# A change to a kernel

A Trainium2 kernel in raw Bass. Each change is traced through the code before it is run; then its result is given, and at the end why.

## The inputs

The reference program's inputs, by name, type and shape:

~~~text
L0_attn_hidden_states: float32 [2, 512, 512]
L0_attn_in_proj_w: float32 [18560, 512]
L0_attn_conv_w: float32 [10240, 1, 4]
L0_attn_conv_b: float32 [10240]
L0_attn_dt_bias: float32 [128]
L0_attn_D: float32 [128]
L0_attn_norm_w: float32 [8192]
L0_attn_out_proj_w: float32 [512, 8192]
L0_ffn_w1: float32 [1376, 512]
L0_ffn_w3: float32 [1376, 512]
L0_ffn_w2: float32 [512, 1376]
L0_ffn_lora_A1: float32 [16, 512]
L0_ffn_lora_B1: float32 [1376, 16]
L0_ffn_lora_A3: float32 [16, 512]
L0_ffn_lora_B3: float32 [1376, 16]
L0_ffn_lora_A2: float32 [16, 1376]
L0_ffn_lora_B2: float32 [512, 16]
~~~

## The kernel

This version passes the check below. Parts that the changes do not touch are left out, as marked.

~~~python
import concourse.bass as bass
from concourse import mybir
from contextlib import ExitStack
P = 128
BATCH, SEQ, DM = 2, 512, 512
CHUNK = 128
NC = SEQ // CHUNK
KT = DM // P
NH, HD, NS, NG = 128, 64, 128, 8
INTER = NH * HD
GH = NH // NG
GC = GH * HD
CT = GC // P
NBLK = CT + 2
BLK_B, BLK_C = CT, CT + 1
# ... lines 16 to 18 left out
QUADS = GH // 4
# ... lines 20 to 24 left out
W_X, W_GATE, W_OUT = NBLK, 2 * KT, CT
# ... lines 26 to 30 left out
BATCH_SLICES = 1 + NG * UNIT_SLICES + FFN_SLICES
RAW = 4
STEP_BLOCKS = [[0, 1, 2], [3, 4, 5], [6, 7], [BLK_B, BLK_C]]
AHEAD = 3
XW_SLOT = [0, 1, 2, 0, 1, 2, 0, 1, 2, 1]
def slot_before(k):
    return max(j for j in range(-NBLK, k) if XW_SLOT[j] == XW_SLOT[k])
class Unit:
    def __init__(self, c, a=0, i=None):
        self.c, self.a, self.i = c, a, i
    def back(self, n=1):
        return Unit(self.c - n, self.a, self.i)
    def value(self, per_unit, k):
        if self.i is None:
            return per_unit * self.c + k
        return self.i * (per_unit * self.a) + (per_unit * self.c + k)
    @property
    def parity(self):
        return self.c % 2
def wait(eng, sem, value):
    if isinstance(value, int) and value <= 0:
        return
    eng.wait_ge(sem, value)
def build(nc, x_in, w_stream, dt_w, f_stream, params, head_rows, const_f, const_seg, out):
# ... lines 55 to 57 left out
    with ctx:
# ... lines 59 to 65 left out
        gw_h = sb("gw_h", [P, W_GATE, 512], f32r)
        gw_l = sb("gw_l", [P, W_GATE, 512], f32r)
        wo_h = sb("wo_h", [P, W_OUT, 512], f32r)
        wo_l = sb("wo_l", [P, W_OUT, 512], f32r)
# ... lines 70 to 77 left out
        dts = sb("dts", [P, 4 * NC + 1, NH])
        gs = sb("gs", [P, 2, 4 * NC + 1, GH])
        cpar = sb("cpar", [P, 2, NBLK * 5])
        nw = sb("nw", [P, 2, CT])
        cs_r = sb("cs_r", [P, 2, QUADS, 512], bf16)
        cs_l = sb("cs_l", [P, 2, QUADS, P], bf16)
# ... lines 84 to 87 left out
        pm = sb("pm", [P, QUADS, 4, CHUNK])
# ... lines 89 to 112 left out
        s_xhi, s_fhi, s_slice, s_turn = sem("s_xhi"), sem("s_fhi"), sem("s_slice"), sem("s_turn")
# ... lines 114 to 118 left out
        s_gs, s_exp, s_tap0, s_yhi = sem("s_gs"), sem("s_exp"), sem("s_tap0"), sem("s_yhi")
        s_silu, s_sg, s_xev, s_sq = sem("s_silu"), sem("s_sg"), sem("s_xev"), sem("s_sq")
# ... lines 121 to 136 left out
        N_SEG, N_TAP = NC * QUADS, NBLK * (TAPS - 1)
        N_XEV = NBLK - 1
# ... lines 139 to 142 left out
        def rings():
            xp, m = [], []
            for c in range(NC):
                xp += [("conv", k) for k in STEP_BLOCKS[c]] + [("gate", (c, 0)), ("gate", (c, 1))]
# ... lines 147 to 149 left out
                m += [("x", k) for k in STEP_BLOCKS[c] if k != BLK_C]
                m += [("st", (c, 0)), ("st", (c, 1))] if c + 1 < NC else []
            assert len(xp) % 2 == 0 and len(m) % 2 == 0
            return {what: n % 2 for n, what in enumerate(xp)}, {what: n % 2 for n, what in enumerate(m)}
        XP_BANK, M_BANK = rings()
        xp_bank = lambda kind, k: XP_BANK[kind, k]
# ... lines 156 to 169 stand in the diff
                for c in range(NC):
                    for kind, off, k in step_slices(c, ga < NG, ga > 0):
                        index[kind, ga + off, k] = n
                        n += 1
            assert n == 1 + NG * UNIT_SLICES
            return index
        INDEX = stream_index()
        def place(b, kind, unit, k):
            def at(g):
                if kind == "x" and k < AHEAD and g == 0:
                    return k if b == 0 else AHEAD + (b - 1) * BATCH_SLICES + INDEX["x", NG, k]
                return AHEAD + b * BATCH_SLICES + INDEX[kind, g, k]
            g = unit.c - b * NG
            if unit.i is None:
                return Unit(at(g))
            a1, a2, a3 = (at(g + unit.a * i) for i in (1, 2, 3))
            assert a3 - a2 == a2 - a1
            return Unit(a1 - (a2 - a1), a2 - a1, unit.i)
        def dt_place(b):
            return Unit(AHEAD + b * BATCH_SLICES)
        def ffn_place(b, k, o=None):
            base = AHEAD + 1 + b * BATCH_SLICES + NG * UNIT_SLICES
# ... lines 192 to 201 stand in the diff
                enter(i)
                for r in range(2):
                    for c in range(NC):
                        step(b, c, Unit(first + r, 2, i), Unit(first + r - 1, 2, i))
# ... lines 206 to 211 stand in the diff
            if c:
                return ub, c - 1
            return None if ub.i is None and ub.c == b * NG else (ub.back(), NC - 1)
        def turn(at):
            return Unit(at.c // RAW, at.a // RAW, at.i)
        def hidden_tiles(eng, b, step):
            for o in range(OT % 2 + 2):
                step(b, Unit(o))
            with eng.Fori(1, OT // 2) as i:
                for r in range(2):
                    step(b, Unit(OT % 2 + r, 2, i))
        def of_batch(b, o):
            return Unit(b * OT + o.c, o.a, o.i)
# ... lines 225 to 233 left out
        def _(sp):
            sp.dma_start(cf[:], const_f.rearrange("n p l -> p n l")).then_inc(s_const, 16)
            for n in range(3):
                sp.dma_start(pm[:, n, :, :], const_seg[n].rearrange("p (a l) -> p a l", a=4)).then_inc(s_const, 16)
            sp.dma_start(dts[:, R_D, :], head_rows[2:3, :].to_broadcast([P, NH])).then_inc(s_const, 16)
            def load_raw(at, src):
                wait(sp, s_slice, at.value(1, 1 - RAW))
                sp.dma_start(raw[:, at.c % RAW, :], src).then_inc(s_raw[at.c % RAW], 16)
            def group(b, unit):
                return Unit(unit.c - b * NG, unit.a, unit.i)
            def load_slice(b, kind, unit, k):
                row = {"x": 0, "gate": W_X, "out": W_X + W_GATE}[kind] + k
                load_raw(place(b, kind, unit, k), w_stream[group(b, unit).value(UNIT_SLICES, row)])
            def load_conv_par(b, unit):
                wait(sp, s_tap, unit.value(N_TAP, -N_TAP))
                sp.dma_start(cpar[:, unit.parity, :], params[group(b, unit).value(1, 0)][:, 0:NBLK * 5]).then_inc(s_par[unit.parity], 16)
            def load_norm_w(b, unit):
                wait(sp, s_omm, unit.value(NC, -NC))
                sp.dma_start(nw[:, unit.parity, :], params[group(b, unit).value(1, 0)][:, NBLK * 5:]).then_inc(s_nw[unit.parity], 16)
            def load_cs(b, unit, c):
                wait(sp, s_seg, unit.value(N_SEG, (c - 1) * QUADS))
                d, h0 = c % 2, group(b, unit).value(GH, 0)
                sp.dma_start(cs_r[0:3, d, :, :].rearrange("p q n -> p (q n)"),
                             css[b, :, c, bass.ds(h0, GH), :].rearrange("p h l -> p (h l)")).then_inc(s_cs[d], 16)
                for p in range(3):
                    sp.dma_start(cs_l[3 + 4 * p:7 + 4 * p, d, :, :],
                                 css[b, p, c, bass.ds(h0, GH), :].rearrange("(q j) l -> j q l", j=4)).then_inc(s_cs[d], 16)
            def step(b, c, ua, ub):
                if ub is not None and c + 1 < NC:
                    load_cs(b, ub, c + 1)
                if ua is not None and c + 1 == NC:
                    load_cs(b, ua, 0)
                    load_conv_par(b, Unit(ua.c + 1, ua.a, ua.i))
                if ua is not None and c == 1:
                    load_norm_w(b, ua)
                base = ua if ua is not None else Unit(ub.c + 1, ub.a, ub.i)
                for kind, off, k in step_slices(c, ua is not None, ub is not None):
                    load_slice(b, kind, Unit(base.c + off, base.a, base.i), k)
            def load_x(b):
                for j in range(NC):
                    sp.dma_start(xtok[:, 0, j, 0:DM], x_in[b, j * P:(j + 1) * P, :]).then_inc(s_xin, 16)
            for b in range(BATCH):
                wait(sp, s_ln, 4 * NC * b)
                load_x(b)
                for n in range(2):
                    sp.dma_start(yacc[:, n * NH:(n + 1) * NH], head_rows[n:n + 1, :].to_broadcast([P, NH])).then_inc(s_xin, 16)
                if b == 0:
                    for k in range(AHEAD):
                        load_slice(b, "x", Unit(0), k)
                    load_conv_par(b, Unit(0))
                load_raw(dt_place(b), dt_w)
                for p in range(3):
                    wait(sp, s_dtc, N_DTC * b + 6 + 2 * p)
# ... lines 287 to 293 stand in the diff
                def hidden(b, o):
                    for k in range(TILE_SLICES):
                        load_raw(ffn_place(b, k, o), f_stream[o.value(TILE_SLICES, 1 + k)])
                hidden_tiles(sp, b, hidden)
                load_raw(ffn_place(b, FFN_SLICES - 1), f_stream[FFN_SLICES - 1])
                for j in range(NC):
                    wait(sp, s_ln, NC * (4 * b + 3) + j + 1)
                    sp.dma_start(out[b, j * P:(j + 1) * P, :], acc[:, j, :]).then_inc(s_out, 16)
            sp.wait_ge(s_out, BATCH * N_OUT_DMA)
            sp.wait_ge(s_par[0], 16 * (BATCH * NG // 2 + 1))
        @block.gpsimd
        def _(pool):
# ... lines 306 to 313 left out
            def low(at, hi, lo, s_high, count):
                wait(pool, s_high, count)
                pool.tensor_tensor(lo, raw[:, at.c % RAW, :], hi.bitcast(fp32), ALU.subtract).then_inc(s_slice, 1)
            def split_slice(b, kind, unit, k):
                at = place(b, kind, unit, k)
                if kind == "x":
                    wait(pool, s_xblk, unit.value(NBLK, slot_before(k) + 1))
                    split(at, xw_h[:, XW_SLOT[k], :], xw_l[:, XW_SLOT[k], :], s_xhi, unit.value(NBLK, k + 1))
                elif kind == "gate":
                    low(at, gw_h[:, k, :], gw_l[:, k, :], s_ghi, unit.value(W_GATE, k + 1))
                else:
                    if k == 0:
                        scale(b, unit, 0)
                    if k + 1 < W_OUT:
                        scale(b, unit, k + 1)
                    low(at, wo_h[:, k, :], wo_l[:, k, :], s_ohi, unit.value(W_OUT, k + 1))
            def scale(b, unit, k):
                at = place(b, "out", unit, k)
                if k == 0:
                    wait(pool, s_nw[unit.parity], Unit(unit.c // 2, unit.a // 2, unit.i).value(16, 16))
                wait(pool, s_raw[at.c % RAW], turn(at).value(16, 16))
                src = raw[:, at.c % RAW, :]
                pool.tensor_tensor(src, src, nw[:, unit.parity, k:k + 1].to_broadcast([P, 512]), ALU.mult).then_inc(s_scaled, 1)
# ... lines 337 to 345 left out
            def decayed(u, c):
                wait(pool, s_xdt, u.value(NC, c + 1))
                wait(pool, s_smm, u.value(2 * (NC - 1), 2 * c))
                pool.tensor_tensor(by_head(xdec[:]), by_head(xdt[:]), heads(gs[:, u.parity, R_DEC + c, :]),
                                   ALU.mult).then_inc(s_xdec, 1)
            def step(b, c, ua, ub):
                lag = lagging(b, c, ub)
                if lag:
                    rstd(*lag)
                if ub is not None and c + 1 < NC:
                    decayed(ub, c)
                base = ua if ua is not None else Unit(ub.c + 1, ub.a, ub.i)
                for kind, off, k in step_slices(c, ua is not None, ub is not None):
                    split_slice(b, kind, Unit(base.c + off, base.a, base.i), k)
# ... lines 360 to 366 left out
            for b in range(BATCH):
                wait(pool, s_out, N_OUT_DMA * b)
                pool.memset(acc[:], 0.0).then_inc(s_zero, 1)
                if b == 0:
                    for k in range(AHEAD):
                        split_slice(b, "x", Unit(0), k)
# ... lines 373 to 379 stand in the diff
                wait(pool, s_omm, (b + 1) * NG * NC)
                split(ffn_place(b, 0), gw_h[:, 4, :], gw_l[:, 4, :], s_fhi, N_FHI * b + 2)
                def hidden(b, o):
# ... lines 383 to 393 left out
        def _(act):
            def conv_first_tap(u, k, n):
                d = u.parity
                wait(act, s_xblk, u.value(NBLK, k + 1))
                if k == 0:
                    wait(act, s_par[d], Unit(u.c // 2, u.a // 2, u.i).value(16, 16))
                free_conv_slot(act, u, k, n)
                act.activation(conv[:, n, :], XP[xp_bank("conv", k)][:], ACT.Identity, bias=cpar[:, d, 5 * k + 4:5 * k + 5],
                               scale=cpar[:, d, 5 * k + 3:5 * k + 4]).then_inc(s_tap0, 1)
            def free_conv_slot(eng, u, k, n):
                c = step_of(k)
                prev = [kk for kk in STEP_BLOCKS[c - 1][n:n + 1] if kk < CT] if c else []
                if prev:
                    wait(eng, s_xtr, u.value(N_XEV, prev[0] + 1))
                elif c == 0 and n < 2:
                    wait(eng, s_silu, u.value(NBLK, -(2 - n) + 1))
                elif c == 0:
                    wait(eng, s_xtr, u.value(N_XEV, STEP_BLOCKS[1][2] + 1 - N_XEV))
            def conv_silu(u, k, n):
                wait(act, s_tap, u.value(N_TAP, 3 * k + 3))
                if k < CT:
                    dst = conv[:, n, :]
                elif k == BLK_B:
                    wait(act, s_cbm, u.value(1, 0))
                    wait(act, s_xtr, u.value(N_XEV, 0))
                    dst = b_ch[:]
                else:
                    dst = c_ch[:, u.parity, :]
                act.activation(dst, conv[:, n, :], ACT.Silu).then_inc(s_silu, 1)
            def keep_tokens(u, k):
                wait(act, s_xtr, u.value(N_XEV, k + 1))
                src = MB[m_bank("x", k)][:]
                if k < CT:
                    if k == 0:
                        wait(act, s_yin, u.value(NC, -NC))
                    act.copy(xtok[:, u.parity, :, k * P:(k + 1) * P], src.rearrange("p (c n) -> p c n", c=NC)).then_inc(s_xev, 1)
                else:
                    wait(act, s_smm, u.value(2 * (NC - 1), 0))
                    act.copy(b_tok[:], src).then_inc(s_xev, 1)
            def decay(u, c, q):
                wait(act, s_seg, u.value(N_SEG, c * QUADS + q + 1))
                wait(act, s_ymm, u.value(2 * NC, 2 * (c - 1) + q // 2 + 1))
                act.activation(pm[:, q, :, :], SG[q % 2][:].rearrange("p (j l) -> p j l", j=4), ACT.Exp).then_inc(s_exp, 1)
            def gate(u, c, h):
                wait(act, s_gmm, u.value(2 * NC, 2 * c + h + 1))
                wait(act, s_yg, u.value(2 * NC, 2 * (c - 1) + h + 1))
                wait(act, s_sq, u.value(2 * NC, 2 * (c - 1) + h + 1))
                act.activation(sg[:, h * HALF:(h + 1) * HALF], XP[xp_bank("gate", (c, h))][:], ACT.Silu).then_inc(s_sg, 1)
            def y_high(u, c, h):
                wait(act, s_ytr, u.value(2 * NC, 2 * c + h + 1))
                wait(act, s_omm, u.value(NC, c))
                act.copy(yT_h[:, 4 * h:4 * h + 4, :], MB[m_bank("y", (c, h))][:].rearrange("p (k n) -> p k n", k=4)).then_inc(s_yhi, 1)
            def squares(u, c, h):
                wait(act, s_yg, u.value(2 * NC, 2 * c + h + 1))
                wait(act, s_rst, u.value(3 * NC, 3 * (c - 1) + 1))
                act.activation(sg[:, h * HALF:(h + 1) * HALF], yacc[:, h * HALF:(h + 1) * HALF], ACT.Square, accum_out=ssq[:, h:h + 1]).then_inc(s_sq, 1)
            def weights_high(at, dst, s_high):
                wait(act, s_raw[at.c % RAW], turn(at).value(16, 16))
                act.copy(dst, raw[:, at.c % RAW, :]).then_inc(s_high, 1)
            def out_high(b, u, k):
                if k == 0:
                    wait(act, s_omm, u.value(NC, 0))
                wait(act, s_scaled, u.value(W_OUT, k + 1))
                act.copy(wo_h[:, k, :], raw[:, place(b, "out", u, k).c % RAW, :]).then_inc(s_ohi, 1)
            def gate_high(b, u, k):
# ... lines 459 to 471 stand in the diff
                    conv_first_tap(ua, k, n)
                if lag:
                    y_high(*lag, 0)
                    y_high(*lag, 1)
                for n, k in enumerate(blocks[1:2]):
                    conv_first_tap(ua, k, n + 1)
# ... lines 478 to 505 stand in the diff
                    act.copy(xT_h[:, kt, :], bank[kt][:]).then_inc(s_trh, 1)
            for b in range(BATCH):
                input_high(2 * b)
# ... lines 509 to 511 left out
                act.activation(xdec[:, 512:1024], xdec[:, 0:512], ACT.Ln, bias=1.0).then_inc(s_sp, 1)
                for n, row in enumerate((R_E, R_DEC, R_CD)):
                    wait(act, s_csm, 4 * b + n + 1)
                    act.activation(dts[:, row:row + NC, :], bank[5 + n][:].rearrange("p (c h) -> p c h", c=NC), ACT.Exp).then_inc(s_dexp, 1)
# ... lines 516 to 522 stand in the diff
                wait(act, f_low, b + 1)
                act.activation(wo_h[:, 2, :], bank[3][:], ACT.Copy, scale=2.0).then_inc(f_lowh, 1)
                def tile_high(b, o):
                    wait(act, f_down, of_batch(b, o).value(1, -1))
                    for n, slot in enumerate((4 + o.c % 2, o.c % 2)):
                        weights_high(ffn_place(b, 2 + n, o), wo_h[:, slot, :], s_whi)
                def hidden(b, o):
# ... lines 530 to 536 left out
                    act.copy(yT_h[:, 4 * d:4 * d + 4, :].rearrange("p a n -> p (a n)"), sg[:, 512:1024]).then_inc(f_hi, 1)
# ... lines 538 to 541 left out
        def _(dve):
            def conv_taps(u, k, n):
                d = u.parity
                src = XP[xp_bank("conv", k)]
                for tap in range(TAPS - 1):
                    sh = tap + 1
                    if tap == 0:
                        wait(dve, s_tap0, u.value(NBLK, k + 1))
                    else:
                        wait(dve, s_tap, u.value(N_TAP, 3 * k + tap))
                    w = 5 * k + (TAPS - 1 - sh)
                    dve.scalar_tensor_tensor(conv[:, n, sh:], src[:, 0:SEQ - sh], cpar[:, d, w:w + 1], conv[:, n, sh:],
                                             op0=ALU.mult, op1=ALU.add).then_inc(s_tap, 1)
            def with_dt(u, c):
                if c == 0:
                    wait(dve, s_xev, u.value(N_XEV, N_XEV))
                    wait(dve, s_gs, u.value(1, 1))
                wait(dve, s_ymm, u.value(2 * NC, 2 * c))
                wait(dve, s_xdec, u.value(NC - 1, min(c, NC - 1)))
                dve.tensor_tensor(by_head(xdt[:]), by_head(xtok[:, u.parity, c, :]), heads(gs[:, u.parity, R_DT + c, :]),
                                  ALU.mult).then_inc(s_xdt, 1)
            def with_d(u, c):
                wait(dve, s_ytr, u.value(2 * NC, 2 * c))
                wait(dve, s_sq, u.value(2 * NC, 2 * c))
                dve.tensor_tensor(by_head(yacc[:]), by_head(xtok[:, u.parity, c, :]), heads(gs[:, u.parity, R_D, :]),
# ... lines 567 to 572 left out
            def scores(u, c, q):
                wait(dve, s_exp, u.value(N_SEG, c * QUADS + q + 1))
                if c == 0 and q == 0:
                    wait(dve, s_cb, u.value(1, 1))
                dve.tensor_tensor(pm[:, q, :, :], pm[:, q, :, :], cb[:, c:c + 1, :].to_broadcast([P, 4, CHUNK]),
                                  ALU.mult).then_inc(s_pm, 1)
# ... lines 579 to 583 left out
            def y_half(u, c, h):
                half = slice(h * HALF, (h + 1) * HALF)
                hs = slice(h * HH, (h + 1) * HH)
                wait(dve, s_ymm, u.value(2 * NC, 2 * c + h + 1))
                wait(dve, s_yin, u.value(NC, c + 1))
                dve.tensor_tensor(yacc[:, half], YD[:], yacc[:, half], ALU.add).then_inc(s_ych, 1)
                if c:
                    dve.tensor_tensor(by_head(ytmp[:]), by_head(YO[:]), heads(gs[:, u.parity, R_E + c, hs]),
                                      ALU.mult).then_inc(s_ych, 1)
                    wait(dve, s_ych, u.value(N_YCH, n_ych(c, h, 1) + 1))
                    dve.tensor_tensor(yacc[:, half], yacc[:, half], ytmp[:], ALU.add).then_inc(s_ych, 1)
                    wait(dve, s_ych, u.value(N_YCH, n_ych(c, h, 2) + 1))
                else:
                    wait(dve, s_ych, u.value(N_YCH, n_ych(c, h, 0) + 1))
                wait(dve, s_sg, u.value(2 * NC, 2 * c + h + 1))
                dve.tensor_tensor(yacc[:, half], yacc[:, half], sg[:, half], ALU.mult).then_inc(s_yg, 1)
            def state(u, c):
                at = 0 if c == 0 else 2 + 3 * (c - 1)
                wait(dve, s_ymm, u.value(2 * NC, 2 * c + 2))
                if c:
                    dve.tensor_tensor(by_head(st[:]), by_head(st[:]), heads(gs[:, u.parity, R_CD + c, :]),
                                      ALU.mult).then_inc(s_st, 1)
                    wait(dve, s_st, u.value(N_ST, at + 1))
                for h in range(2):
                    half = slice(h * HALF, (h + 1) * HALF)
                    wait(dve, s_smm, u.value(2 * (NC - 1), 2 * c + h + 1))
                    src = MB[m_bank("st", (c, h))]
                    if c:
# ... lines 612 to 617 stand in the diff
                if ub is not None:
                    if c == 0:
                        wait(dve, s_cbm, ub.value(1, 1))
                        dve.tensor_copy(cb[:], MB[m_bank("cb", 0)][:].rearrange("p (c l) -> p c l", c=NC)).then_inc(s_cb, 1)
# ... lines 622 to 639 stand in the diff
                y_half(ub, c, 1)
                if c + 1 < NC:
                    state(ub, c)
            def stats(n, j, src):
# ... lines 644 to 646 left out
            def normalise(n, j, dst, src, residual=None):
# ... lines 648 to 650 left out
                if residual is not None:
# ... lines 652 to 662 left out
            for d in range(2):
                for q in range(QUADS):
                    dve.tensor_copy(cs_r[:, d, q, :].rearrange("p (j l) -> p j l", j=4), pm[:, 1, :, :]).then_inc(s_init, 1)
                    dve.tensor_copy(cs_l[:, d, q, :], pm[:, 2, 0, :]).then_inc(s_init, 1)
            for b in range(BATCH):
# ... lines 668 to 686 left out
                link(dve.tensor_scalar(dts[:, 0:NC, :], rows(z), DT_MIN, DT_MAX, ALU.max, ALU.min), 4)
                link(dve.tensor_tensor(rows(dA), dts[:, 0:NC, :], every(1), ALU.mult), 5)
                dve.wait_ge(s_csm, 4 * b + 4)
                link(dve.tensor_copy(cs_part(0), bank[4][:]), 6)
                link(dve.tensor_tensor(st[:, 0:512], bank[4][:], cs_part(0), ALU.subtract), 7)
                link(dve.tensor_copy(cs_part(1), st[:, 0:512]), 8)
                link(dve.tensor_tensor(st[:, 512:1024], st[:, 0:512], cs_part(1), ALU.subtract), 9)
# ... lines 694 to 700 stand in the diff
                add_out(last, NC - 1)
                dve.wait_ge(s_acc, NG * NC * (b + 1))
                for j in range(NC):
# ... lines 704 to 739 left out
        def _(pe):
# ... lines 741 to 746 left out
            def enter(i):
                for key, (s, n, k, u) in held.items():
                    held[key] = (s, n, k, Unit(u.c - 2, 2, i))
                enter.seen = dict(held)
            def leave(i):
                for key, (s, n, k, u) in held.items():
                    s0, n0, k0, u0 = enter.seen[key]
                    assert s is s0 and k == k0 and u.c == u0.c + 2
                    held[key] = (s, n, k, Unit(u.c + 2 * i))
            def products3(out, lhs, rhs, first=True, last=True):
                (lh, ll), (rh, rl) = lhs, rhs
                pe.matmul(out, lh, rh, start=first, stop=False)
                pe.matmul(out, ll, rh, start=False, stop=False)
                return pe.matmul(out, lh, rl, start=False, stop=last)
            def project(u, k, at):
                take(xp_bank("conv", k), "xp", s_tap, N_TAP, 3 * k + 3, u)
                wait(pe, s_slice, at.value(1, 1))
                n = XW_SLOT[k]
                for kt in range(KT):
                    col = slice(kt * P, (kt + 1) * P)
                    mm = products3(XP[xp_bank("conv", k)][:], (xw_h[:, n, col], xw_l[:, n, col]),
                                   (xT_h[:, kt, :], xT_l[:, kt, :]), kt == 0, kt == KT - 1)
                mm.then_inc(s_xblk, 1)
            def gate(b, u, c, h):
                take(xp_bank("gate", (c, h)), "xp", s_sg, 2 * NC, 2 * c + h + 1, u)
                if c == 0 and h == 0:
                    wait(pe, s_slice, place(b, "gate", u, W_GATE - 1).value(1, 1))
                for kt in range(KT):
                    tok = slice(c * P, (c + 1) * P)
                    mm = products3(XP[xp_bank("gate", (c, h))][:], (xT_h[:, kt, tok], xT_l[:, kt, tok]),
                                   (gw_h[:, 2 * kt + h, :], gw_l[:, 2 * kt + h, :]), kt == 0, kt == KT - 1)
                mm.then_inc(s_gmm, 1)
            def exponents(u, c, q):
                if q == 0:
                    wait(pe, s_cs[c % 2], u.value(128, 64 * (c // 2) + 64))
                wait(pe, s_exp, u.value(N_SEG, c * QUADS + q - 1))
                pe.matmul(SG[q % 2][:], cs_l[:, c % 2, q, :], cs_r[:, c % 2, q, :], start=True, stop=False)
                pe.matmul(SG[q % 2][:], id_b[:], mask_b[:].rearrange("p a l -> p (a l)"), start=False, stop=True).then_inc(s_seg, 1)
            def y_half(u, c, h):
                prev = n_ych(c, 0, 1 if c else 0) + 1 if h else (n_ych(c - 1, 1, 1 if c > 1 else 0) + 1 if c else n_ych(NC - 1, 1, 1) + 1 - N_YCH)
                wait(pe, s_ych, u.value(N_YCH, prev))
                if c:
                    wait(pe, s_st, u.value(N_ST, 2 + 3 * (c - 1)))
                    pe.matmul(YO[:], c_ch[:, u.parity, c * P:(c + 1) * P], st[:, h * HALF:(h + 1) * HALF], start=True, stop=True)
                wait(pe, s_xdt, u.value(NC, c + 1))
                for n in range(HH):
                    head = h * HH + n
                    q, j = divmod(head, 4)
                    if j == 0:
                        wait(pe, s_pm, u.value(N_SEG, c * QUADS + q + 1))
                    mm = pe.matmul(YD[:, n * HD:(n + 1) * HD], pm[:, q, j, :], xdt[:, head * HD:(head + 1) * HD], start=True, stop=True)
                mm.then_inc(s_ymm, 1)
            def transpose_y(u, c, h):
                wait(pe, s_yg, u.value(2 * NC, 2 * c + h + 1))
                take(m_bank("y", (c, h)), "m", s_ylo, 2 * NC, 2 * c + h + 1, u)
                for n in range(4):
                    k = 4 * h + n
                    mm = pe.transpose(MB[m_bank("y", (c, h))][:, n * P:(n + 1) * P], yacc[:, k * P:(k + 1) * P], IDENT)
# ... lines 805 to 813 stand in the diff
                                   k == 0, k == CT - 1)
                mm.then_inc(s_omm, 1)
            def transpose_x(u, k, n):
                wait(pe, s_silu, u.value(NBLK, k + 1))
                take(m_bank("x", k), "m", s_xev, N_XEV, k + 1, u)
                src = conv[:, n, :] if k < CT else b_ch[:]
                for c in range(NC):
                    mm = pe.transpose(MB[m_bank("x", k)][:, c * P:(c + 1) * P], src[:, c * P:(c + 1) * P], IDENT)
                mm.then_inc(s_xtr, 1)
            def states(u, c):
                wait(pe, s_xdec, u.value(NC - 1, c + 1))
                for h in range(2):
                    take(m_bank("st", (c, h)), "m", s_st, N_ST, (0 if c == 0 else 3 * c) + h + 1, u)
                    pe.matmul(MB[m_bank("st", (c, h))][:], b_tok[:, c * P:(c + 1) * P], xdec[:, h * HALF:(h + 1) * HALF],
                              start=True, stop=True).then_inc(s_smm, 1)
            def score_base(u):
                take(m_bank("cb", 0), "m", s_cb, 1, 1, u)
                wait(pe, s_silu, u.value(NBLK, NBLK))
                for c in range(NC):
# ... lines 833 to 841 stand in the diff
                        wait(pe, s_xev, ub.value(N_XEV, N_XEV))
                    exponents(ub, c, 0)
                    exponents(ub, c, 1)
                for k in blocks[:1]:
                    project(ua, k, place(b, "x", ua, k))
                if lag:
                    transpose_y(*lag, 0)
                    transpose_y(*lag, 1)
                for k in blocks[1:2]:
                    project(ua, k, place(b, "x", ua, k))
                if ub is not None:
                    exponents(ub, c, 2)
                    exponents(ub, c, 3)
                for k in blocks[2:]:
                    project(ua, k, place(b, "x", ua, k))
                if lag:
                    project_out(b, *lag)
                if ub is not None:
                    gate(b, ub, c, 0)
                    y_half(ub, c, 0)
                    gate(b, ub, c, 1)
                for n, k in enumerate(blocks[:2]):
                    if k != BLK_C:
                        transpose_x(ua, k, n)
                if ub is not None:
                    y_half(ub, c, 1)
                for n, k in enumerate(blocks[2:]):
                    transpose_x(ua, k, n + 2)
                if ub is not None:
                    if c + 1 < NC:
                        states(ub, c)
# ... lines 873 to 880 left out
            pe.wait_ge(s_init, 2 + 4 * QUADS)
            for b in range(BATCH):
                transpose_input(2 * b)
                pe.wait_ge(s_trl, KT * (2 * b + 1))
                wait(pe, s_slice, dt_place(b).value(1, 1))
# ... lines 886 to 895 left out
                for j in range(NC):
                    mm = pe.matmul(bank[4][:, j * P:(j + 1) * P], sg[:, j * P:(j + 1) * P], TRI_LE, start=True, stop=True)
                mm.then_inc(s_csm, 1)
# ... lines 899 to 905 stand in the diff
                project_out(b, last, NC - 1)
                transpose_input(2 * b + 1)
                pe.wait_ge(s_trl, KT * (2 * b + 2))
                wait(pe, s_slice, ffn_place(b, 0).value(1, 1))
# ... lines 910 to 914 left out
                def up(b, o):
                    oo, d = of_batch(b, o), o.c % 2
                    wait(pe, f_g, oo.value(1, 0))
                    for n in range(2):
                        wait(pe, s_slice, ffn_place(b, n, o).value(1, 1))
# ... lines 920 to 922 left out
                    wait(pe, s_slice, ffn_place(b, 2, o).value(1, 1))
# ... lines 924 to 927 left out
                def down(b, o):
                    oo, d = of_batch(b, o), o.c % 2
                    start = o.i is None and o.c == 0
                    wait(pe, s_slice, ffn_place(b, 3, o).value(1, 1))
# ... lines 932 to 941 left out
                def hidden(b, o):
                    up(b, o)
                    if o.i is not None or o.c:
                        down(b, o.back())
                hidden_tiles(pe, b, hidden)
                down(b, Unit(OT - 1))
# ... lines 948 to 952 left out
                wait(pe, s_slice, ffn_place(b, FFN_SLICES - 1).value(1, 1))
# ... lines 954 to 957 left out
def kernel(L0_attn_hidden_states, L0_attn_in_proj_w, L0_attn_conv_w, L0_attn_conv_b, L0_attn_dt_bias, L0_attn_D,
# ... lines 959 to 965 left out
    conv_dim = INTER + 2 * NG * NS
    w_in = np.asarray(L0_attn_in_proj_w)
    def rows_of(first, count):
        return w_in[first:first + count].reshape(count, KT, P).transpose(2, 1, 0)
    def channels(g, k):
        if k < CT:
            return g * GC + k * P
        return INTER + (k - CT) * NG * NS + g * NS
    w_out = np.asarray(L0_attn_out_proj_w)
    stream = np.empty((NG * UNIT_SLICES + AHEAD, P, 512), f32)
    for g in range(NG):
        at = g * UNIT_SLICES
        for k in range(NBLK):
            stream[at + k] = rows_of(INTER + channels(g, k), P).reshape(P, 512)
        gate = rows_of(g * GC, GC)
        for kt in range(KT):
            for h in range(2):
                stream[at + W_X + 2 * kt + h] = gate[:, kt, h * HALF:(h + 1) * HALF]
        for k in range(CT):
            c0 = g * GC + k * P
            stream[at + W_X + W_GATE + k] = w_out[:, c0:c0 + P].T
    stream[NG * UNIT_SLICES:] = stream[0:AHEAD]
# ... lines 988 to 991 left out
    params = np.empty((NG + 1, P, NBLK * 5 + CT), f32)
    for g in range(NG + 1):
        for k in range(NBLK):
            c0 = channels(g % NG, k)
            params[g, :, 5 * k:5 * k + TAPS] = conv_w[c0:c0 + P]
            params[g, :, 5 * k + TAPS] = conv_b[c0:c0 + P]
        for k in range(CT):
            c0 = (g % NG) * GC + k * P
            params[g, :, NBLK * 5 + k] = norm_w[c0:c0 + P]
# ... lines 1001 to 1031 left out
    args = {n: nc.dram_tensor(n, a.shape, _mybir.dt.from_np(a.dtype), kind="ExternalInput").ap() for n, a in arrays.items()}
# ... lines 1033 to 1036 left out
~~~

## The check

Each version is built for the chip and then run in the instruction-level simulator with its race detector on. The run must end, and the outputs must be finite and agree with the reference within bounds. A version can fail by a data race, a semaphore race, a deadlock, NaN or inf, wrong values, a read of memory that it has not written, or a refusal by the build. The simulator fills memory that was never written with NaN and refuses most reads of bytes that still belong to an earlier tile.

## Change 1, to the kernel above

~~~diff
--- before.py
+++ after.py
@@ -156,14 +156,14 @@
         m_bank = lambda kind, k: M_BANK[kind, k]
         step_of = lambda k: next(c for c in range(NC) if k in STEP_BLOCKS[c])
         STREAM = [
-            [("x", 0, k) for k in (3, 4, 5)] + [("out", -1, k) for k in range(W_OUT)],
-            [("x", 0, 6), ("x", 0, 7), ("x", 0, BLK_B)],
+            [("gate", -1, k) for k in range(4, W_GATE)] + [("x", 0, k) for k in (3, 4, 5)] + [("out", -1, k) for k in range(6)],
+            [("out", -1, k) for k in range(6, W_OUT)] + [("x", 0, 6), ("x", 0, 7), ("x", 0, BLK_B)],
             [("x", 0, BLK_C)],
-            [("x", 1, k) for k in range(AHEAD)] + [("gate", 0, k) for k in range(W_GATE)],
+            [("x", 1, k) for k in range(AHEAD)] + [("gate", 0, k) for k in range(4)],
         ]
         def step_slices(c, has_a, has_b):
             return [(kind, off, k) for kind, off, k in STREAM[c]
-                    if (has_b if kind == "out" else has_a)]
+                    if (has_b if kind != "x" and off == -1 else has_a)]
         def stream_index():
             index, n = {}, 1
             for ga in range(NG + 1):
@@ -192,10 +192,9 @@
             if o is None:
                 return Unit(base + k)
             return Unit(base + 1 + TILE_SLICES * o.c + k, TILE_SLICES * o.a, o.i)
-        def schedule(eng, b, step, enter=lambda i: None, leave=lambda i: None):
+        def schedule(eng, b, first_unit, step, enter=lambda i: None, leave=lambda i: None):
             first = b * NG
-            for c in range(NC):
-                step(b, c, Unit(first), None)
+            first_unit(b, Unit(first))
             for c in range(NC):
                 step(b, c, Unit(first + 1), Unit(first))
             with eng.Fori(1, NG // 2) as i:
@@ -206,6 +205,13 @@
             leave(NG // 2 - 1)
             for c in range(NC):
                 step(b, c, None, Unit(first + NG - 1))
+        def by_steps(step):
+            def first_unit(b, u):
+                for c in range(NC):
+                    step(b, c, u, None)
+            return first_unit
+        def slot_of(k):
+            return STEP_BLOCKS[step_of(k)].index(k)
         def lagging(b, c, ub):
             if ub is None:
                 return None
@@ -287,7 +293,7 @@
                     sp.dma_start(css[b, p].rearrange("c h l -> h c l"),
                                  cs_part(p).rearrange("h (c l) -> h c l", c=NC)).then_inc(s_scr, 16)
                 wait(sp, s_scr, 48 * (b + 1))
-                schedule(sp, b, step)
+                schedule(sp, b, by_steps(step), step)
                 wait(sp, s_acc, (b + 1) * NG * NC)
                 load_x(b)
                 load_raw(ffn_place(b, 0), f_stream[0])
@@ -373,7 +379,7 @@
                 norm_scale(4 * b)
                 wait(pool, f_end, b)
                 split(dt_place(b), gw_h[:, 0, :], gw_l[:, 0, :], s_fhi, N_FHI * b + 1)
-                schedule(pool, b, step)
+                schedule(pool, b, by_steps(step), step)
                 rstd(Unit((b + 1) * NG - 1), NC - 1)
                 norm_scale(4 * b + 1)
                 norm_scale(4 * b + 2)
@@ -459,13 +465,42 @@
                 if k == 0:
                     wait(act, s_gmm, u.value(2 * NC, 0))
                 weights_high(place(b, "gate", u, k), gw_h[:, k, :], s_ghi)
+            def unit_heads(b, u):
+                g = Unit(u.c - b * NG, u.a, u.i)
+                act.copy(gs[:, u.parity, :, :], dts[:, :, bass.ds(g.value(GH, 0), GH)]).then_inc(s_gs, 1)
+            def first_unit(b, u):
+                unit_heads(b, u)
+                for k in range(NBLK + 2):
+                    if k < NBLK:
+                        conv_first_tap(u, k, slot_of(k))
+                    if 0 < k <= NBLK:
+                        conv_silu(u, k - 1, slot_of(k - 1))
+                    if 2 <= k < NBLK + 1:
+                        keep_tokens(u, k - 2)
+                for k in range(4):
+                    gate_high(b, u, k)
+            def last_scan(b, c, ub):
+                lag = lagging(b, c, ub)
+                decay(ub, c, 0)
+                decay(ub, c, 1)
+                for k in range(4, W_GATE) if c == 0 else ():
+                    gate_high(b, ub, k)
+                decay(ub, c, 2)
+                decay(ub, c, 3)
+                gate(ub, c, 0)
+                gate(ub, c, 1)
+                y_high(*lag, 0)
+                y_high(*lag, 1)
+                for k in {0: range(6), 1: range(6, W_OUT)}.get(c, ()):
+                    out_high(b, ub, k)
+                squares(ub, c, 0)
+                squares(ub, c, 1)
             def step(b, c, ua, ub):
                 lag = lagging(b, c, ub)
-                blocks = STEP_BLOCKS[c] if ua is not None else []
+                if ua is None:
+                    return last_scan(b, c, ub)
+                blocks = STEP_BLOCKS[c]
                 if ub is not None:
-                    if c == 0:
-                        g = Unit(ub.c - b * NG, ub.a, ub.i)
-                        act.copy(gs[:, ub.parity, :, :], dts[:, :, bass.ds(g.value(GH, 0), GH)]).then_inc(s_gs, 1)
                     decay(ub, c, 0)
                     decay(ub, c, 1)
                 for n, k in enumerate(blocks[:1]):
@@ -478,28 +513,29 @@
                 if ub is not None:
                     decay(ub, c, 2)
                     decay(ub, c, 3)
+                for k in range(4, W_GATE) if c == 0 else ():
+                    gate_high(b, ub, k)
+                for k in range(6, W_OUT) if c == 1 else ():
+                    out_high(b, ub, k)
                 for n, k in enumerate(blocks[2:]):
                     conv_first_tap(ua, k, n + 2)
                 for n, k in enumerate(blocks):
                     conv_silu(ua, k, n)
-                outs, gates = c == 0 and ub is not None, c == NC - 1 and ua is not None
-                for k in range(W_OUT // 2) if outs else ():
+                for k in range(4) if c == 0 else ():
                     out_high(b, ub, k)
-                if ub is not None:
-                    gate(ub, c, 0)
-                    gate(ub, c, 1)
-                for k in range(W_GATE // 2) if gates else ():
-                    gate_high(b, ua, k)
+                gate(ub, c, 0)
+                gate(ub, c, 1)
                 for k in blocks:
                     if k != BLK_C:
                         keep_tokens(ua, k)
-                for k in range(W_OUT // 2, W_OUT) if outs else ():
+                for k in range(4, 6) if c == 0 else ():
                     out_high(b, ub, k)
-                for k in range(W_GATE // 2, W_GATE) if gates else ():
-                    gate_high(b, ua, k)
-                if ub is not None:
-                    squares(ub, c, 0)
-                    squares(ub, c, 1)
+                if c == NC - 1:
+                    unit_heads(b, ua)
+                    for k in range(4):
+                        gate_high(b, ua, k)
+                squares(ub, c, 0)
+                squares(ub, c, 1)
             def input_high(n):
                 for kt in range(KT):
                     wait(act, s_tr, KT * n + kt + 1)
@@ -516,7 +552,7 @@
                 wait(act, s_dexp, 3 * (b + 1))
                 wait(act, s_dtc, N_DTC * b + 4)
                 wait(act, s_const, 16 * 5)
-                schedule(act, b, step)
+                schedule(act, b, first_unit, step)
                 for h in range(2):
                     y_high(Unit((b + 1) * NG - 1), NC - 1, h)
                 input_high(2 * b + 1)
@@ -612,6 +648,9 @@
                         dve.tensor_tensor(st[:, half], src[:], st[:, half], ALU.add).then_inc(s_st, 1)
                     else:
                         dve.tensor_copy(st[:, half], src[:]).then_inc(s_st, 1)
+            def first_unit(b, u):
+                for k in range(NBLK):
+                    conv_taps(u, k, slot_of(k))
             def step(b, c, ua, ub):
                 lag = lagging(b, c, ub)
                 blocks = STEP_BLOCKS[c] if ua is not None else []
@@ -622,18 +661,21 @@
                     with_dt(ub, c)
                 for n, k in enumerate(blocks[:1]):
                     conv_taps(ua, k, n)
+                if ua is None:
+                    for q in range(QUADS):
+                        scores(ub, c, q)
                 if lag:
                     y_low(*lag, 0)
                     y_low(*lag, 1)
                 for n, k in enumerate(blocks[1:]):
                     conv_taps(ua, k, n + 1)
-                if ub is None:
-                    return
-                scores(ub, c, 0)
-                scores(ub, c, 1)
+                if ua is not None:
+                    scores(ub, c, 0)
+                    scores(ub, c, 1)
                 with_d(ub, c)
-                scores(ub, c, 2)
-                scores(ub, c, 3)
+                if ua is not None:
+                    scores(ub, c, 2)
+                    scores(ub, c, 3)
                 if lag:
                     add_out(*lag)
                 y_half(ub, c, 0)
@@ -694,7 +736,7 @@
                 link(dve.tensor_copy(cs_part(2), st[:, 512:1024]), 10)
                 dve.wait_ge(s_scr, 48 * (b + 1))
                 dve.wait_ge(s_zero, b + 1)
-                schedule(dve, b, step)
+                schedule(dve, b, first_unit, step)
                 last = Unit((b + 1) * NG - 1)
                 y_low(last, NC - 1, 0)
                 y_low(last, NC - 1, 1)
@@ -805,9 +847,9 @@
                 mm.then_inc(s_ytr, 1)
             def project_out(b, u, c):
                 take(m_bank("out", c), "m", s_acc, NC, c + 1, u)
-                if c == 0:
-                    wait(pe, s_slice, place(b, "out", u, W_OUT - 1).value(1, 1))
                 for k in range(CT):
+                    if c == 0:
+                        wait(pe, s_slice, place(b, "out", u, k).value(1, 1))
                     if k % 4 == 0:
                         wait(pe, s_ylo, u.value(2 * NC, 2 * c + k // 4 + 1))
                     mm = products3(MB[m_bank("out", c)][:], (yT_h[:, k, :], yT_l[:, k, :]), (wo_h[:, k, :], wo_l[:, k, :]),
@@ -833,9 +875,35 @@
                     tok = slice(c * P, (c + 1) * P)
                     mm = pe.matmul(MB[m_bank("cb", 0)][:, tok], b_ch[:, tok], c_ch[:, u.parity, tok], start=True, stop=True)
                 mm.then_inc(s_cbm, 1)
+            def first_unit(b, u):
+                for k in range(NBLK + 1):
+                    if k < NBLK:
+                        project(u, k, place(b, "x", u, k))
+                    if k >= 2:
+                        transpose_x(u, k - 2, slot_of(k - 2))
+            def last_scan(b, c, ub):
+                lag = lagging(b, c, ub)
+                if c == 0:
+                    score_base(ub)
+                    wait(pe, s_xev, ub.value(N_XEV, N_XEV))
+                exponents(ub, c, 0)
+                exponents(ub, c, 1)
+                gate(b, ub, c, 0)
+                exponents(ub, c, 2)
+                exponents(ub, c, 3)
+                gate(b, ub, c, 1)
+                transpose_y(*lag, 0)
+                transpose_y(*lag, 1)
+                project_out(b, *lag)
+                y_half(ub, c, 0)
+                y_half(ub, c, 1)
+                if c + 1 < NC:
+                    states(ub, c)
             def step(b, c, ua, ub):
                 lag = lagging(b, c, ub)
-                blocks = STEP_BLOCKS[c] if ua is not None else []
+                if ua is None:
+                    return last_scan(b, c, ub)
+                blocks = STEP_BLOCKS[c]
                 if ub is not None:
                     if c == 0:
                         score_base(ub)
@@ -899,7 +967,7 @@
                 pe.wait_ge(s_dexp, 3 * (b + 1))
                 pe.wait_ge(s_dtc, N_DTC * (b + 1))
                 held.clear()
-                schedule(pe, b, step, enter, leave)
+                schedule(pe, b, first_unit, step, enter, leave)
                 last = Unit((b + 1) * NG - 1)
                 transpose_y(last, NC - 1, 0)
                 transpose_y(last, NC - 1, 1)
~~~

### Trace

1. Inventory, in diff order.
 - `STREAM`/`step_slices`: gate slices 4..7 of ub move to the next unit's step 0, and out 6, 7 to step 1. This touches `raw`, `s_slice`, `INDEX`.
 - `schedule`: `first_unit` replaces four steps. SP and Pool keep `by_steps`. `slot_of` gives the conv slot.
 - ACT: `unit_heads` (`gs`, `s_gs`), `first_unit`, `last_scan`, and reordered `gate_high`/`out_high`.
 - DVE: `first_unit`, and scores before `y_low` in the last unit.
 - PE: per-k slice waits in `project_out`, `first_unit`, `last_scan`.

2. Do the slice counts still match? ga=0 gives 3+3+1+3+4 = 14. Each of ga=1..7 gives 4+3+6, 2+3, 1, 3+4 = 26. ga=8 gives 4+6+2 = 12. 14+182+12 = 208 = 8*26, so `assert n == 1 + NG * UNIT_SLICES` holds. Gates 0..3 of g sit in ga=g and gates 4..7 in ga=g+1. Loop units 1..7 are 26 apart, so `a3 - a2 == a2 - a1` holds. Stride 52 is divisible by RAW=4, so `turn` and the slot are stable. Order within a kind is 0..7 per unit, matching `unit.value(W_GATE, k + 1)` and the `s_ohi`, `s_scaled` counts.

3. Is `gw_h[:, 4..7]` overwritten under a reader? `gate_high` waits only at k=0 for `s_gmm` of all earlier units. ACT issues k=4..7 later on the same in-order queue, and no PE gate of the new unit runs before slice `W_GATE - 1`. Pool's `low` follows `s_ghi`. `wo_h` 6 and 7 inherit the k=0 `s_omm` wait likewise. Closed.

4. Does `first_unit` deadlock on conv slots? XP banks for conv 0..9 are 0,1,0,1,0,1,0,1,0,1 by the printed ring order.
 - ACT k=3 needs `s_xtr` 1. PE transposes block 0 after project(2), and that needs silu(0), issued by ACT at k=1.
 - k=5 needs `s_xtr` 3; block 2 is transposed after project(4).
 - k=6 needs 4, given after project(5). k=7 needs 5, given after project(6).
 - k=8 needs block 6, so `s_xtr` 7, given after project(8). project(8) needs only taps of block 6, and silu(6) is issued at ACT k=7.
 - k=9 needs 8, given after project(9), with silu(7) at ACT k=8.
 - The tail: PE k=10 transposes block 8 after silu(8) at ACT k=9. ACT k=10 does silu(9) and keep(8). ACT k=11 is empty.
 No cycle appears. The counts end at 10 silus, 9 transposes and 9 evacuations.

5. Can a shared M bank stall it? transpose_x(k) may wait for keep(k-1). ACT issues that at its iteration k+1, needing project(k+1) and transpose k-1, both earlier on PE. The `take` calls order bank release.

6. Slot reuse in `xw_h`: block 8 waits for block 5, block 9 for block 7, and next x0, x1, x2 for blocks 6, 9, 8. All are projected without needing the later gate slices. Closed by `slot_before`.

7. `unit_heads(ua)` now runs in step 3, beside ub. It writes the parity last used by unit ub-1. Its readers are DVE and Pool `decayed`. ACT's `gate(ub, ...)` has waited for `s_yg` from ub, which DVE issues after ub-1's work, and DVE's `with_dt` at c=3 waited for `s_xdec` 3. WAR is ordered. For the first unit, `dts` is complete: ACT waits `s_dexp` 3(b+1), `s_dtc` +4 and `s_const` 80 (five loads) first. `with_dt` waits `s_gs` u+1, still one increment per unit.

8. Steady step 0 on ACT: gate_high 4..7 need raw slots freed by gates 0..3 from step 3, already available. PE's gate waits slice 7 only after `project_out`. out_high 0..3 need x3..5 split, hence project(0..2); project(2) precedes the lagging `project_out`, so it waits for none of them. out_high(0) needs all lagging `s_omm`, served by y_high earlier in the step and DVE `y_low`.

9. Does Pool deadlock at the step boundary? split out 5 first calls `scale(b, unit, 6)`, whose slice SP loads in step 1. SP first waits in `load_cs` for `s_seg` +4 and in `load_norm_w` for `s_omm` 4·ub. The former comes from step 0's exponents, the latter from the lagging project_out in step 0. Neither needs `low` of out 5. Raw reuse for out 6 needs out 2 done, earlier in Pool order. ACT out_high(5) needs only scale(5), issued at k=4. Closed.

10. Steady step 1: PE project_out(ub,0) waits out 0..7. ACT issues y_high, first_tap(4), decay 2, 3, then out_high 6, 7, before first_tap(5). project(5) needs taps of block 3 only. Pool reaches out 6 after `rstd` and `decayed`; the latter needs `with_dt(ub,1)` and states of step 0. `nw` of ua has the other parity.

11. Steady step 3: gate_high(0) waits all ub gates on PE, behind y_half(0). It sits before squares, and PE/DVE y_half do not need squares of the same c. Pool x slices need projects 8, 9, already issued.

12. `last_scan`: PE gate(0) at c=0 waits gate 7; ACT gives gate_high 4..7 after decay 1, and PE has issued exponents 0, 1. Then exponents 2, 3 need `s_exp` 1 and 2. DVE scores 0..3 need decay 2, 3, which ACT issues before y_high, and they need `s_cb`, copied first. `y_low` then serves project_out. `with_d` still waits `s_ytr` and `s_sq` before overwriting `yacc`. At c=0 out_high 0..5 follow y_high; at c=1, 6 and 7 follow it, so project_out proceeds. Half 0 and half 1 gate banks differ, and both prior holders were released by `s_sg` in the preceding step.

13. `held` entering the Fori comes from a full step of units 1 and 0, whose order on PE is unchanged, so `leave`'s assertion sees the same holders. The omitted first-unit gates and states affect only the first `take` calls.

14. PSUM: the Trainium skill's PSUM page says two engines must not touch one bank and quadrant together. ACT's first tap on bank k%2 precedes DVE taps via `s_tap0`, and PE reuses the bank after `s_tap`. Different blocks use the other bank. Ordered.

15. `rstd` and lines inside `take` are left out, and no guess is made. The riskiest new access is the late write of `gw_h` 4..7 and `wo_h` 6..7, closed by ACT queue order behind the k=0 waits and the slice waits on PE. The forecast is a pass.

Verdict before the run: it passes the check (chance of passing: 82 in 100).

### Result

The version passed the check.

## Why change 1 passed

A near version deadlocked:

~~~text
DeadlockException: Deadlock detected!
simulate(): machine quiescent with 48 timeline(s) still parked — deadlock:
  core 0 I-12164: parked on SemWait { wait: SyncWait { sync_type: semaphore, id: 116, ant_name: Some("s_slice"), wait_mode: sem_ge_imm, wait_value: Some(204), wait_reg: None }, receive_overhead_ns: 29 }
  core 0 I-1218
~~~

From that version to this one:

~~~diff
--- before.py
+++ after.py
@@ -482,9 +482,10 @@
             def last_scan(b, c, ub):
                 lag = lagging(b, c, ub)
-                for q in range(QUADS):
-                    decay(ub, c, q)
-                if c == 0:
-                    for k in range(4, W_GATE):
-                        gate_high(b, ub, k)
+                decay(ub, c, 0)
+                decay(ub, c, 1)
+                for k in range(4, W_GATE) if c == 0 else ():
+                    gate_high(b, ub, k)
+                decay(ub, c, 2)
+                decay(ub, c, 3)
                 gate(ub, c, 0)
                 gate(ub, c, 1)
~~~

The likeliest break was the last unit's step 0 in `last_scan`. On the tensor queue, `gate(b, ub, c, 0)` stands between exponents 1 and 2. It waits for `place(b, "gate", u, W_GATE - 1)`. Gate slices 4 to 7 are now loaded in this step, and Pool's `low` adds each `s_slice` count only after ScalarE's `gate_high` has raised `s_ghi`.

The version that passed issues `decay` 0 and 1, then `gate_high` 4 to 7, then `decay` 2 and 3. From this step, decays 0 and 1 need only exponents 0 and 1, already issued (their `s_ymm` wait is for the unit before), so the slices complete and the gate can run.

The near version issued all four decays first. `decay(ub, 0, 2)` waits on `s_seg` for exponent 2, which stands behind the gate. The gate waits for slice 7, whose high part stands behind that decay: a cycle.

The message fits. Through `ga` 7 the index has used 1 + 14 + 182 = 197 places, so the last unit's gate 7 has index 200 and, with `AHEAD` 3, place 203 in batch 0. `value(1, 1)` is 204, the parked wait on `s_slice`. The message names no engine; the tensor gate wait is the likely owner. The deciding rule comes from the code: each engine meets its waits in queue order.

The trace in hindsight. Step 12 decided it: "ACT gives gate_high 4..7 after decay 1, and PE has issued exponents 0, 1" is exactly the order that the near version lacked.

Step 14 is false in "Different blocks use the other bank". Blocks 0 and 2 both use bank 0, as step 4's own list shows; only adjacent blocks alternate, and `take` with `s_tap` orders reuse.

Steps 5 and 13 rest on `take`, whose body is left out, and step 13 on the contents of `held`. The pass settles in the simulator the doubts on `take`, `held` and `rstd`; a chip was not run. Step 15 ranked the late weight writes as riskiest, though the `last_scan` order was the tighter place.

To carry over. When weight loads move into a step where the consuming matmul stands between two producers on its queue, check that the engine making the weights does so before it waits for anything behind that matmul. Recheck this in each specialised tail step.
